# A change to a kernel

A Trainium2 kernel in raw Bass. Each change is traced through the code before it is run; then its result is given, and at the end why.

## The inputs

From the reference program:

~~~python
kernel_name = 'mk_seq_postln_d2_jaxref_r8_927d2f'
~~~

The reference program's inputs, by name, type and shape:

~~~text
L0_attn_x: float32 [4, 512, 256]
L0_attn_wq: float32 [256, 2048]
L0_attn_w_down: float32 [256, 128]
L0_attn_w_up: float32 [128, 4096]
L0_attn_wo: float32 [2048, 256]
L0_ffn_W_router: float32 [256, 8]
L0_ffn_W_gate: float32 [256, 688]
L0_ffn_W_up: float32 [256, 688]
L0_ffn_W_down: float32 [688, 256]
L0_ffn_sA_gate: float32 [256, 8]
L0_ffn_sB_gate: float32 [8, 688]
L0_ffn_sA_up: float32 [256, 8]
L0_ffn_sB_up: float32 [8, 688]
L0_ffn_sA_down: float32 [688, 8]
L0_ffn_sB_down: float32 [8, 256]
L0_ffn_A_gate: float32 [8, 256, 8]
L0_ffn_B_gate: float32 [8, 8, 688]
L0_ffn_A_up: float32 [8, 256, 8]
L0_ffn_B_up: float32 [8, 8, 688]
L0_ffn_A_down: float32 [8, 688, 8]
L0_ffn_B_down: float32 [8, 8, 256]
L0_ffn_expert_bias: float32 [8]
L1_attn_Wq: float32 [256, 2048]
L1_attn_Wk: float32 [256, 2048]
L1_attn_Wv: float32 [256, 2048]
L1_attn_Wo: float32 [2048, 256]
L1_attn_bo: float32 [256]
L1_ffn_gate_w: float32 [64, 256]
L1_ffn_w_gate: float32 [64, 256, 176]
L1_ffn_w_up: float32 [64, 256, 176]
L1_ffn_w_down: float32 [64, 176, 256]
L1_ffn_sw_gate: float32 [256, 352]
L1_ffn_sw_up: float32 [256, 352]
L1_ffn_sw_down: float32 [352, 256]
~~~

## The kernel

This version passes the check below. Parts that the changes do not touch are left out, as marked.

~~~python
from contextlib import ExitStack
import numpy as np
import concourse.bass as bass
from concourse import mybir
ALU = mybir.AluOpType
ACT = mybir.ActivationFunctionType
AX_X = mybir.AxisListType.X
F32 = mybir.dt.float32
F32R = mybir.dt.float32r
BF16 = mybir.dt.bfloat16
U32 = mybir.dt.uint32
P = 128
BATCH, T, D = 4, 512, 256
TOK = BATCH * T
TILES = TOK // P
TPB = T // P
KD = D // P
HEADS, DH = 16, 128
PAIRS = HEADS // 2
STEPS = 2 * BATCH
EPS = 1e-5
F0, E0, R0 = 688, 8, 8
NL = (1 + E0) * R0
NA = E0 + 2 * NL
FT0 = 6
F0S = [(i * 115, 115) for i in range(4)] + [(460, 114), (574, 114)]
M0 = 115
# ... lines 28 to 43 left out
def program(nc, io, out):
    ctx = ExitStack()
    with ctx:
# ... lines 47 to 51 left out
        ps = ctx.enter_context(nc.psum_tensor("ps", [P, 8, 512], F32))
        BS, BA, BW, BO = 0, 2, 4, 7
        def place(name, kb, shape, dt=F32):
            with ExitStack() as stack:
                if kb:
                    stack.enter_context(nc.sbuf_tensor(name + "_below", [P, int(kb * 256)], F32))
                return stack.enter_context(nc.sbuf_tensor(name, shape, dt))
# ... lines 59 to 64 left out
        xT = [place(f"xT{h}", 20 + 16 * h, [P, KD, TOK], F32R) for h in range(2)]
        cT = [place(f"cT{h}", 52 + 8 * h, [P, TOK], F32R) for h in range(2)]
        c_tok = [place("c_tok0", 68, [P, BATCH, TPB - 1, DH], F32R), place("c_tok1", 199, [P, BATCH, TPB - 1, DH], F32R)]
        causal = place("causal", 74, [P, T], BF16)
        c_end = place("c_end", 170, [P, BATCH, DH])
        rope = place("rope_sb", 76, [P, 2, T])
        wq_in = place("wq_in", 80, [P, KD, 2 * DH])
        wk_in = place("wk_in", 82, [P, 2 * DH])
# ... lines 73 to 78 stand in the diff
        nm = place("nm", 153.25, [P, 2, TPB])
        rs = place("rs", 153.5, [P, 2, TPB])
        rinv = place("rinv", 153.75, [P, 2, TPB])
        wd_in = place("wd_in", 154, [P, KD, DH])
# ... lines 83 to 98 stand in the diff
        ldn = place("ldn", 140, [NL, D])
        gu = [place(f"gu{h}", 20 + 11 * h, [P, KD, 2, F0], F32R) for h in range(2)]
        lb = [place(f"lb{h}", 42 + 5.5 * h, [NL, 2, F0], F32R) for h in range(2)]
        la = [place(f"la{h}", 53 + 1.25 * h, [P, KD, NA], F32R) for h in range(2)]
        x1T = [[place(f"x1T{i}{h}", at + 4 * h, [P, KD, T], F32R) for h in range(2)] for i, at in enumerate((60, 102))]
        xaT = [place(f"xaT{h}", 56 + 12 * h, [NL, 2, T], F32R) for h in range(2)]
        gated = [place(f"gated{h}", 72 + 2 * h, [M0, T]) for h in range(2)]
        hidT = place("hidT", 76, [M0, FT0, T])
        hid_low = place("hid_low", 76, [M0, FT0, T], F32R)
        hid_high = [place(f"hid_high{j}", at, [M0, 2, T], F32R) for j, at in enumerate((170, 186, 154))]
        haT = place("haT", 88, [NL, T])
        xa = place("xa", 90, [P, TPB, 2 * NL])
        ha = place("ha", 92.5, [P, TPB, NL])
# ... lines 112 to 177 left out
        same = place("same", 40, [P, GROUPS, P], F32R)
# ... lines 179 to 207 left out
        ks_dram = nc.dram_tensor("ks_dram", [2, CH], F32, kind="Internal").ap()
        bo_sb = place("bo_sb", 18, [P, D])
        ones = place("ones", 19, [P, 1])
        x_in = [sem(f"x_in{b}") for b in range(BATCH)]
        wd_loaded, wvo_loaded = sem("wd_loaded"), sem("wvo_loaded")
        wq_loaded, wk_loaded = sem("wq_loaded"), sem("wk_loaded")
        zeroed, consts_ready = sem("zeroed"), sem("consts_ready")
        x_turned, xhi_ready, xlo_ready = sem("x_turned"), sem("xhi_ready"), sem("xlo_ready")
# ... lines 216 to 221 stand in the diff
        wq_hi, wq_lo, wk_hi, wk_lo = sem("wq_hi"), sem("wq_lo"), sem("wk_hi"), sem("wk_lo")
        proj_ready, products_ready, roped = sem("proj_ready"), sem("products_ready"), sem("roped")
        scores_ready, negmax_ready, probs_ready = sem("scores_ready"), sem("negmax_ready"), sem("probs_ready")
# ... lines 225 to 230 stand in the diff
        gw_turned, consts4 = sem("gw_turned"), sem("consts4")
        x3_ready, x3_turned, x3hi_ready, x3lo_ready = sem("x3_ready"), sem("x3_turned"), sem("x3hi_ready"), sem("x3lo_ready")
        logits4, nmx4_ready, exp4, scored = sem("logits4"), sem("nmx4_ready"), sem("exp4"), sem("scored")
        gate4_ready, gated4_ready, hid4_ready = sem("gate4_ready"), sem("gated4_ready"), sem("hid4_ready")
        marked_ready, marked_turned, kept_ready, slots_turned = (
            sem("marked_ready"), sem("marked_turned"), sem("kept_ready"), sem("slots_turned"))
        down4, shared_done = sem("down4"), sem("shared_done")
# ... lines 238 to 245 left out
        sums_loaded_first = (16, 32, 16 * PAIRS, 16 * PAIRS)
# ... lines 247 to 280 left out
        hidhi_ready, hidhi_first = pt_copied, 4 * STEPS * PAIRS
        hidlo_ready, hidlo_first = ptlo_ready, 3 * STEPS * PAIRS
        x2_ready, x2hi_ready, x2lo_ready = sem("x2_ready"), sem("x2hi_ready"), sem("x2lo_ready")
        LOOK = 4
        PROJECTIONS = STEPS * PAIRS
# ... lines 286 to 306 left out
        w0_pieces = [([h[:, k, w, :] for h in gu], gu_in[:, k, w, :]) for k in range(KD) for w in range(2)]
# ... lines 308 to 319 left out
        def _(sp):
            for b in range(BATCH):
                sp.dma_start(acc[:, b * TPB:(b + 1) * TPB, :], x_dram[b]).then_inc(x_in[b], 16)
            def load_pair(g):
                wait_past(sp, wq_lo, g)
                sp.dma_start(wq_in[:], wq_dram[:, :, bass.ds(g * (2 * DH), 2 * DH)]).then_inc(wq_loaded, 16)
                wait_past(sp, wk_lo, g)
                sp.dma_start(wk_in[:].rearrange("p (h d) -> p h d", h=2),
                             wup_dram[:, bass.ds(g * 2, 2), 0, :]).then_inc(wk_loaded, 16)
            load_pair(0)
            sp.dma_start(rope[:], io["rope"].rearrange("w p t -> p w t")).then_inc(rope_loaded, 16)
            sp.dma_start(wv[:], wup_dram[:, :, 1, :]).then_inc(wvo_loaded, 16)
# ... lines 332 to 338 stand in the diff
                for w, name in enumerate(("gate", "up")):
                    sp.dma_start(lb_in[0:R0, w, :], io["L0_ffn_sB_" + name]).then_inc(lb_loaded, 16)
                    sp.dma_start(lb_in[R0:NL, w, :], io["L0_ffn_B_" + name].rearrange("e r n -> (e r) n")).then_inc(lb_loaded, 16)
                sp.dma_start(la_in[:, :, 0:E0], io["L0_ffn_W_router"].rearrange("(k p) n -> p k n", p=P)).then_inc(la_loaded, 16)
                for w, name in enumerate(("gate", "up")):
                    at = E0 + w * NL
                    sp.dma_start(la_in[:, :, at:at + R0], io["L0_ffn_sA_" + name].rearrange("(k p) n -> p k n", p=P)).then_inc(la_loaded, 16)
                    for k in range(KD):
                        sp.dma_start(la_in[:, k, at + R0:at + NL].rearrange("p (e r) -> p e r", r=R0),
                                     io["L0_ffn_A_" + name].rearrange("e (k p) r -> k p e r", p=P)[k]).then_inc(la_loaded, 16)
            for lo, hi, size in ((0, 4, 115), (4, 6, 114)):
                inner = slice(F0S[lo][0], F0S[hi - 1][0] + size)
                sp.dma_start(dn[0:size, lo:hi, 0:D],
                             io["L0_ffn_W_down"][inner, :].rearrange("(i p) n -> p i n", p=size)).then_inc(dn_loaded, 16)
                sp.dma_start(dn[0:size, lo:hi, D:D + R0],
                             io["L0_ffn_sA_down"][inner, :].rearrange("(i p) n -> p i n", p=size)).then_inc(dn_loaded, 16)
                for i in range(lo, hi):
                    sp.dma_start(dn[0:size, i, D + R0:D + NL].rearrange("p (e r) -> p e r", r=R0),
# ... lines 357 to 360 left out
            sp.wait_ge(roped, 4 * STEPS * PAIRS)
            load_small()
            sp.dma_start(bo_sb[:], io["L1_attn_bo"].rearrange("(a e) -> a e", a=1).broadcast_to([P, D])).then_inc(dn_loaded, 16)
            sp.wait_ge(acc_added, 4 * STEPS * PAIRS)
            sp.dma_start(ldn[0:R0, :], io["L0_ffn_sB_down"]).then_inc(dn_loaded, 16)
            sp.dma_start(ldn[R0:NL, :], io["L0_ffn_B_down"].rearrange("e r n -> (e r) n")).then_inc(dn_loaded, 16)
            def load_chunk(c):
                cols = bass.ds(c * CH, CH)
# ... lines 369 to 374 left out
                sp.dma_start(wo3_in[:], wo3_dram[:, bass.ds(c * PPC, PPC), :]).then_inc(wo3_loaded, 16)
# ... lines 376 to 445 left out
        def _(pool):
# ... lines 447 to 457 left out
            def rotate(dst, b, idx, parity, scores_before):
                pool.wait_ge(products_ready, 2 * idx + 2)
                if scores_before is not None:
                    pool.wait_ge(scores_ready, scores_before)
                byc, bys = prod[parity]
                for h in range(2):
                    r = slice(64 * h, 64 * h + 64)
                    nc.gpsimd.tensor_tensor(dst[0:64, h, b, :], byc[r, 0, :], bys[r, 1, :],
                                            ALU.subtract).then_inc(roped, 1)
                    nc.gpsimd.tensor_tensor(dst[64:128, h, b, :], bys[r, 0, :], byc[r, 1, :],
                                            ALU.add).then_inc(roped, 1)
# ... lines 469 to 475 stand in the diff
                    b = (n + LOOK) // 2 % BATCH
                    if last and n == 2:
                        pool.wait_ge(roped, 4 * (g * STEPS + LOOK + n))
                        root(1)
                        pool.wait_ge(rstd_ready, 1)
# ... lines 481 to 487 stand in the diff
            pair(PAIRS - 1, False, True)
            def x2_rest(b):
                pool.wait_ge(x2hi_ready, b + 1)
                t = slice(b * TPB, b * TPB + TPB)
                nc.gpsimd.memset(x2[0][:, t, D - 1:D].bitcast(F32), 1.0).then_inc(x2_ones, 1)
# ... lines 493 to 498 stand in the diff
            x2_rest(0)
            pool.wait_ge(acc_added, 4 * STEPS * PAIRS)
            pool3_done = [0, 0]
            def halve(whole, hi, lo, ready, between=None):
                one = ones[0:whole.shape[0], :]
                if len(whole.shape) == 3:
                    one = one.rearrange("p (a n) -> p a n", a=1)
# ... lines 506 to 510 left out
                nc.gpsimd.tensor_tensor(lo, whole, hi.bitcast(F32), ALU.subtract).then_inc(ready, 1)
# ... lines 512 to 516 left out
            def halve_wk3(c, between=None):
# ... lines 518 to 520 left out
                else:
                    o = [w[:, bass.ds(c - 1, 1), :, :].rearrange("p c k n -> p (c k) n") for w in wk3_later]
                halve(wk3_in[:], o[0], o[1], wk3_ready, between)
            def centre_wv3(c):
                pool.wait_ge(wv3_loaded, 32 * c + 32)
                nc.gpsimd.tensor_tensor(wv3[:], wv3_in[:], wv_end[:].rearrange("p (a n) -> p a n", a=1).broadcast_to([P, KD, CH]),
                                        ALU.subtract).then_inc(wv3_ready, 1)
# ... lines 528 to 557 left out
            def chunk3(c, first, last):
                for b in range(BATCH):
                    n = c * BATCH + b
                    for i in range(TPB):
# ... lines 562 to 565 left out
                        if not (first and b == 0 and i == 0):
# ... lines 567 to 621 left out
            for s in range(GROUPS):
                nc.gpsimd.indirect_dma_start(out=xg[:, s, :], out_offset=None, in_=rows_dram,
                                             in_offset=bass.IndirectOffsetOnAxis(ap=gidx[:, s:s + 1], axis=0)).then_inc(gathered[s // 4], 16)
            pool.wait_ge(sidx_ready, 1)
            for s in range(SCATTERED):
# ... lines 627 to 633 left out
                nc.gpsimd.indirect_dma_start(out=sums_dram, out_offset=bass.IndirectOffsetOnAxis(ap=sidx[:, s:s + 1], axis=0),
# ... lines 635 to 638 left out
        def _(act):
            def copy(o, i):
                return nc.scalar.activation(o, i, ACT.Copy)
            def split_wq(g):
                act.wait_ge(wq_loaded, 16 * g + 16)
                nc.scalar.activation(wq[0][:], wq_in[:], ACT.Copy, scale=SCALE).then_inc(wq_hi, 1)
            def split_wk(g):
                act.wait_ge(wk_loaded, 16 * g + 16)
                copy(wk[0][:], wk_in[:]).then_inc(wk_hi, 1)
            def x_halves(b):
                for k in range(KD):
                    act.wait_ge(x_turned, 2 * b + k + 1)
                    copy(xT[0][:, k, b * T:(b + 1) * T], ps[:, 2 * b + k, :]).then_inc(xhi_ready, 1)
# ... lines 652 to 657 stand in the diff
            x_halves(0)
            act.wait_ge(wd_loaded, 16)
            copy(wd[0][:], wd_in[:]).then_inc(wd_hi, 1)
            x_halves(1)
            x_halves(2)
            c_halves(0)
            x_halves(3)
            for b in range(1, BATCH):
                c_halves(b)
            split_wq(0)
            split_wk(0)
            for b in range(BATCH):
                act.wait_ge(c_turned, b + 1)
                copy(c_tok[0][:, b, :, :], ps[:, 4 + b, 0:(TPB - 1) * P].rearrange("p (i l) -> p i l", i=TPB - 1))
                copy(c_end[:, b, :], ps[:, 4 + b, (TPB - 1) * P:T]).then_inc(ctok_ready, 1)
            for j in range(4):
                act.wait_ge(wv_turned, j + 1)
                copy(wvT[:, 4 * j:4 * j + 4, :], ps[:, (0, 1, 4, 5)[j], :].rearrange("p (i l) -> p i l", i=4)).then_inc(wvT_ready, 1)
# ... lines 676 to 681 stand in the diff
                    act.wait_ge(proj_ready, PROJECTIONS)
                if n == 5:
                    act.wait_ge(la_loaded, 8 * 16)
                if n == 6:
                    act.wait_ge(lb_loaded, 64)
                for m in w0_hi_at[n]:
                    halves, whole = w0_pieces[m]
                    copy(halves[0], whole).then_inc(w0_hi, 1)
            def x1_halves(b):
                for k in range(KD):
                    act.wait_ge(x1_turned, b * KD + (k + 1))
                    copy(x1T[b % 2][0][:, k, :], ps[:, x1_bank(b) + k, :]).then_inc(x1hi_ready, 1)
            def step(g, n, first, last):
                s = g * STEPS + n
                start = first and n == 0
                hh = n % 2
                def exps(i):
                    act.wait_ge(negmax_ready, 4 * s + i + 1)
                    if not (first and n < 2) and i == 0:
                        act.wait_ge(transposed, 3 * s - 3)
                    off = P * (i * (i + 1) // 2)
                    nc.scalar.activation(probs[hh][:, off:off + (i + 1) * P], ps[:, BS + i % 2, 0:(i + 1) * P], ACT.Exp,
                                         bias=nm[:, hh, i:i + 1], scale=-1.0,
                                         accum_out=rs[:, hh, i:i + 1]).then_inc(probs_ready, 1)
                exps(0)
# ... lines 707 to 712 stand in the diff
                if n == 3 and not last:
                    act.wait_ge(proj_ready, s + LOOK)
                    split_wq(g + 1)
                if n == 4 and not last:
                    act.wait_ge(proj_ready, s + LOOK)
                    split_wk(g + 1)
                act.wait_ge(transposed, 3 * s + 1)
                if not start:
                    act.wait_ge(pv_done, s)
                copy(pT[:, 0, 0:2 * P], ps[:, BW + 2, 0:2 * P])
                copy(pT[:, 1, P:2 * P], ps[:, BW + 2, 2 * P:3 * P]).then_inc(pt_copied, 1)
                act.wait_ge(transposed, 3 * s + 2)
                copy(pT[:, :, 2 * P:3 * P], ps[:, BW, 0:3 * P].rearrange("p (k q) -> p k q", q=P)).then_inc(pt_copied, 1)
# ... lines 726 to 731 stand in the diff
                    ffn_weights_halves(n)
            def pair(g, first, last):
                for n in range(STEPS):
                    step(g, n, first, last)
            pair(0, True, False)
            with act.Fori(1, PAIRS - 1) as g:
                pair(g, False, False)
# ... lines 739 to 744 stand in the diff
                                     ACT.Sigmoid).then_inc(sig_ready, 1)
            def xa_halves(b):
                for w in range(2):
                    act.wait_ge(xa_turned, b * 2 + (w + 1))
                    copy(xaT[0][:, w, :], ps[0:NL, xa_bank(b) + w, :]).then_inc(xahi_ready, 1)
            def x2_halves(b, bank):
                for k in range(KD):
                    act.wait_ge(x2_turned, b * KD + (k + 1))
                    copy(x2T[b][0][:, k, :], ps[:, bank + k, :]).then_inc(x2Thi_ready, 1)
            def x2_rows(b):
                act.wait_ge(x2_ready, b * TPB + TPB)
                t = bass.ds(b * TPB, TPB)
                copy(x2[0][:, t, 0:D - 1], acc[:, t, 0:D - 1]).then_inc(x2hi_ready, 1)
            def dn_halves(j):
                act.wait_ge(dn_loaded, 13 * 16)
                if j:
                    act.wait_ge(acc_added, 4 * STEPS * PAIRS)
                if j == 0:
                    copy(dn_high[0][:], dn[:, 0:3, :]).then_inc(dn_hi, 1)
                else:
                    copy(dn_high[1][:, 0:1, :], dn[:, 3:4, :])
                    copy(dn_high[1][0:114, 1:3, :], dn[0:114, 4:6, :]).then_inc(dn_hi, 1)
            def ffn0(b, last):
                for m, (f, size) in enumerate(F0S):
                    act.wait_ge(gate_ready, b * FT0 + (m + 1))
                    if m >= 2:
                        act.wait_ge(hid_ready, b * FT0 + (m - 1))
                    nc.scalar.activation(gated[m % 2][0:size, :], ps[0:size, m % 2, :], ACT.Silu).then_inc(gated_ready, 1)
                    act.wait_ge(hid_ready, b * FT0 + (m + 1))
                    copy(hid_high[m // 2][0:size, m % 2, :], hidT[0:size, m, :]).then_inc(hidhi_ready, 1)
# ... lines 775 to 781 left out
                    scores0(b + 1)
                    xa_halves(b + 1)
                else:
                    x2_halves(1, 4)
                    x2_halves(2, 4)
                act.wait_ge(ha_turned, b + 1)
                copy(haT[:], ps[0:NL, 6, :]).then_inc(haT_ready, 1)
                if not last:
# ... lines 790 to 795 stand in the diff
                ffn0(b, b == BATCH - 1)
            def relu(o, i):
                return nc.scalar.activation(o, i, ACT.Relu)
            def keys(n, p, bank=1):
                act.wait_ge(k_ready, 4 * n + (p + 1))
                if p == 0 and not (isinstance(n, int) and n == 0):
                    act.wait_ge(g_ready, 2 * n)
                relu(k3[0][:, p, :], ps[:, bank, :]).then_inc(khi_ready, 1)
            def grams(n, half):
                for k in (1, 0):
# ... lines 806 to 809 left out
                    copy(g3[:, k, :], ps[:, 2 + k, :]).then_inc(g_copied, 1)
# ... lines 811 to 813 left out
            def turned(u):
# ... lines 815 to 817 left out
                copy(qn3[0][:], ps[:, 4, :].rearrange("p (j t) -> p j t", j=PPC)).then_inc(qnhi_ready, 1)
            def x3_halves(b):
                for k in range(KD):
                    act.wait_ge(x3_turned, b * KD + (k + 1))
                    copy(x3T[b][0][:, k, :], ps[:, x3_bank(b, k), :]).then_inc(x3hi_ready, 1)
            def chunk3(c, first, last):
                for b in range(BATCH):
                    n = c * BATCH + b
                    for i in range(TPB):
                        u = c * (BATCH * TPB) + (b * TPB + i)
                        start = first and b == 0
# ... lines 829 to 836 left out
                        if i == 0:
# ... lines 838 to 840 left out
                            for h in range(2):
                                r = slice(64 * h, 64 * h + 64)
                                copy(kvT[0][r, :, r], ps[r, 2, :].rearrange("p (j e) -> p j e", j=PPC)[:, :, r]).then_inc(kvhi_ready, 1)
                        if i == 1:
                            for k in range(2):
# ... lines 846 to 848 left out
                                copy(kvo[0][:, 2 * k:2 * k + 2, :], ps[:, 3 + 2 * k, :].rearrange("p (j n) -> p j n", j=2)
                                     ).then_inc(kvohi_ready, 1)
                        if not (start and i == 0):
                            turned(u - 1)
# ... lines 853 to 856 left out
                        if i == 3 and last and b == 2:
                            act.wait_ge(sw_loaded, 5 * 16)
                            act.wait_ge(gw_turned, 1)
                            copy(gwT[0][:], ps[:, 5, 0:KD * E1].rearrange("p (k e) -> p k e", k=KD)).then_inc(sw_hi, 1)
                            act.wait_ge(q_ready, (BLOCKS - 1) * TPB)
                            copy(sw[0][:], sw_in[:]).then_inc(sw_hi, 1)
# ... lines 863 to 874 left out
            turned(BLOCKS * TPB - 1)
# ... lines 876 to 894 left out
            def shared_rows(b, h):
# ... lines 896 to 898 left out
                copy(o, ps[:, shared_bank(b, h), :].rearrange("p (i n) -> p i n", i=2)).then_inc(shared_done, 1)
# ... lines 900 to 919 left out
            def turned_rows(s):
# ... lines 921 to 923 left out
                copy(xsT[s % 2][:], ps[:, 0, 0:KD * P].rearrange("p (k n) -> p k n", k=KD)).then_inc(xsT_ready, 1)
# ... lines 925 to 942 left out
            for s in range(GROUPS):
                act.wait_ge(hE_turned, s + 1)
                copy(hET[:], ps[0:IH, 0, 0:2 * P].rearrange("p (k n) -> p k n", k=2)).then_inc(hET_ready, 1)
# ... lines 946 to 966 left out
        def _(dve):
            def rest(o, whole, hi):
                return nc.vector.tensor_tensor(o, whole, hi.bitcast(F32), ALU.subtract)
            def split_wq(g):
                dve.wait_ge(wq_hi, g + 1)
                nc.vector.scalar_tensor_tensor(out=wq[1][:], in0=wq_in[:], scalar=SCALE, in1=wq[0][:].bitcast(F32),
                                               op0=ALU.mult, op1=ALU.subtract).then_inc(wq_lo, 1)
# ... lines 974 to 976 left out
            def products(idx, parity, early):
                dve.wait_ge(proj_ready, idx + 1)
                if not early:
                    dve.wait_ge(roped, 4 * idx - 4)
# ... lines 981 to 1008 left out
            for idx in range(LOOK - 1):
                products(idx, idx % 2, idx < 2)
# ... lines 1011 to 1019 left out
            def tiles(b):
                return [acc[:, bass.ds(b * TPB + i, 1), :] for i in range(TPB)]
            def statistics(tiles, n):
# ... lines 1023 to 1030 left out
                if n is not None:
                    dve.wait_ge(rstd_ready, n)
            def step(g, n, first, last):
                s = g * STEPS + n
# ... lines 1035 to 1043 left out
                if n <= STEPS - LOOK or not last:
                    products(s + (LOOK - 1), (n + 1) % 2, False)
                top(2)
                top(3)
                if not (first and n == 0):
                    add(s - 1, (n - 1) % STEPS)
# ... lines 1050 to 1052 left out
                rest(pT_low[:, 0, 0:2 * P], ps[:, BW + 2, 0:2 * P], pT[:, 0, 0:2 * P])
                rest(pT_low[:, 1, P:2 * P], ps[:, BW + 2, 2 * P:3 * P], pT[:, 1, P:2 * P]).then_inc(ptlo_ready, 1)
                for i in (2, 3):
                    dve.wait_ge(pt_copied, 4 * s + 2 * i - 2)
                    q = slice(i * P, (i + 1) * P)
                    rest(pT_low[:, :, q], ps[:, BW + i - 2, 0:3 * P].rearrange("p (k q) -> p k q", q=P), pT[:, :, q]).then_inc(ptlo_ready, 1)
# ... lines 1059 to 1062 left out
                if last:
# ... lines 1064 to 1066 left out
                    if n == 3:
                        dve.wait_ge(rstd_ready, 1)
                        for i, a in enumerate(tiles(0)):
                            nc.vector.tensor_scalar(a, a, meanvar[:, i, 0:1], rstd[:, i:i + 1],
                                                    ALU.subtract, ALU.mult).then_inc(x1_ready, 1)
                    if n == 6:
                        x1_rests(0)
                    if n in w0_lo_at:
                        for m in w0_lo_at[n]:
                            halves, whole = w0_pieces[m]
                            dve.wait_ge(w0_hi, w0_first + m + 1)
                            rest(halves[1], whole, halves[0]).then_inc(w0_lo, 1)
# ... lines 1079 to 1082 left out
            def add(s, n):
                b, hh = n // 2, n % 2
                dve.wait_ge(rinv_ready, s + 1)
                for i in range(TPB):
                    dve.wait_ge(out_ready, 2 * s + i // 2 + 1)
# ... lines 1088 to 1090 left out
                    nc.vector.scalar_tensor_tensor(out=a, in0=ps[:, BW + i // 2, (i % 2) * D:(i % 2 + 1) * D],
                                                   scalar=rinv[:, hh, i:i + 1], in1=a,
                                                   op0=ALU.mult, op1=ALU.add).then_inc(acc_added, 1)
            def pair(g, first, last):
                for n in range(STEPS):
                    step(g, n, first, last)
            pair(0, True, False)
            with dve.Fori(1, PAIRS - 1) as g:
                pair(g, False, False)
            pair(PAIRS - 1, False, True)
            def norm1(b):
                statistics(tiles(b), 2 * b)
                dve.wait_ge(x1_turned, 2 * b)
                for i, a in enumerate(tiles(b)):
                    nc.vector.tensor_scalar(x1s[:, i, :], a, meanvar[:, i, 0:1], rstd[:, i:i + 1],
                                            ALU.subtract, ALU.mult).then_inc(x1_ready, 1)
                for i, a in enumerate(tiles(b)):
                    link(nc.vector.tensor_scalar(a, a, meanvar[:, i, 0:1], rstd[:, i:i + 1], ALU.subtract, ALU.mult))
# ... lines 1109 to 1147 left out
            def xa_rests(b):
                for w in range(2):
                    dve.wait_ge(xahi_ready, b * 2 + (w + 1))
                    rest(xaT[1][:, w, :], ps[0:NL, xa_bank(b) + w, :], xaT[0][:, w, :]).then_inc(xalo_ready, 1)
# ... lines 1152 to 1155 left out
            def norm2(b):
                for i, a in enumerate(tiles(b)):
                    nc.vector.tensor_scalar(a, a, meanvar[:, i, 0:1], rstd[:, i:i + 1],
                                            ALU.subtract, ALU.mult).then_inc(x2_ready, 1)
# ... lines 1160 to 1163 left out
            def hid_rest(b, m):
                size = F0S[m][1]
                dve.wait_ge(hidhi_ready, hidhi_first + b * FT0 + (m + 1))
                rest(hid_low[0:size, m, :], hidT[0:size, m, :], hid_high[m // 2][0:size, m % 2, :]).then_inc(hidlo_ready, 1)
            def dn_rest(j):
                dve.wait_ge(dn_hi, dn_first + j + 1)
                if j == 0:
                    rest(dn_low[:, 0:3, :], dn[:, 0:3, :], dn_high[0][:]).then_inc(dn_lo, 1)
                else:
                    rest(dn_low[:, 3:4, :], dn[:, 3:4, :], dn_high[1][:, 0:1, :])
                    rest(dn_low[0:114, 4:6, :], dn[0:114, 4:6, :], dn_high[1][0:114, 1:3, :]).then_inc(dn_lo, 1)
            def ffn0(b, last):
                for m, (f, size) in enumerate(F0S):
                    dve.wait_ge(gated_ready, b * FT0 + (m + 1))
# ... lines 1178 to 1194 left out
                hid_rest(b, FT0 - 1)
# ... lines 1196 to 1200 left out
                for i in range(TPB):
# ... lines 1202 to 1205 left out
                    nc.vector.tensor_tensor(ha[:, i, :].rearrange("p (e r) -> p e r", r=R0),
                                            ps[:, i, D:D + NL].rearrange("p (e r) -> p e r", r=R0),
# ... lines 1208 to 1224 left out
            add(STEPS * PAIRS - 1, STEPS - 1)
            xa_rests(0)
            dve.wait_ge(acc_added, 4 * STEPS * PAIRS)
            for b in range(BATCH):
                ffn0(b, b == BATCH - 1)
            def relu_rest(o, whole, hi):
                return nc.vector.scalar_tensor_tensor(out=o, in0=whole, scalar=0.0, in1=hi.bitcast(F32),
                                                      op0=ALU.max, op1=ALU.subtract)
# ... lines 1233 to 1235 left out
            def turned(u):
# ... lines 1237 to 1242 left out
            def statistics16(b, source, between=None):
                for t in range(b * TPB, b * TPB + TPB):
                    if between is not None and t == b * TPB + TPB // 2:
# ... lines 1246 to 1253 left out
            def rows4(b):
                dve.wait_ge(rstd_ready, b + 9)
                for i in range(TPB):
                    t = b * TPB + i
                    nc.vector.tensor_scalar(rows[b][:, i, 0:D], acc[:, t, :], meanvar16[:, t, 0:1], rstd16[:, t:t + 1],
                                            ALU.subtract, ALU.mult).then_inc(x3_ready, 1)
# ... lines 1260 to 1267 left out
            def chunk3(c, first, last):
                for b in range(BATCH):
                    n = c * BATCH + b
                    for i in range(TPB):
                        u = c * (BATCH * TPB) + (b * TPB + i)
                        start = first and b == 0
# ... lines 1274 to 1296 left out
                        if not (start and i == 0):
                            turned(u - 1)
# ... lines 1299 to 1314 left out
                        if first and b == 1 and i == 1:
# ... lines 1316 to 1337 left out
            turned(BLOCKS * TPB - 1)
# ... lines 1339 to 1451 left out
            def rest_of_outputs(s):
                dve.wait_ge(y_scaled, s + 1)
                nc.vector.scalar_tensor_tensor(out=y_rest[s % 2][:], in0=ps[:, 3, 0:D], scalar=wslot[:, s:s + 1], in1=y_in[s % 2][:],
                                               op0=ALU.mult, op1=ALU.subtract).then_inc(y_rest_ready, 1)
# ... lines 1456 to 1517 left out
            def last_tiles():
                b = BATCH - 1
                dve.wait_ge(rstd_ready, 13 + b)
                for t in range(b * TPB, b * TPB + TPB):
                    nc.vector.tensor_scalar(fin[:, t, :], fin[:, t, :], meanvar16[:, t, 0:1], rstd16[:, t:t + 1],
                                            ALU.subtract, ALU.mult).then_inc(last_done, 1)
# ... lines 1524 to 1531 left out
        def _(pe):
# ... lines 1533 to 1536 left out
            def turn_x(b):
                pe.wait_ge(x_in[b], 16)
                for k in range(KD):
# ... lines 1540 to 1542 left out
                    last.then_inc(x_turned, 1)
# ... lines 1544 to 1560 left out
            for b in range(BATCH):
# ... lines 1562 to 1569 left out
                last.then_inc(c_turned, 1)
            def project(which, b, idx, g):
                if not (isinstance(idx, int) and idx == 0):
                    pe.wait_ge(products_ready, 2 * idx)
# ... lines 1574 to 1592 left out
            def multiply_wv_wo(j):
                pe.wait_ge(wvT_ready, max(j // 2 + 1, (1, 1, 1, 2, 3, 4, 1, 1)[j]))
                if j >= 6:
                    pe.wait_ge(u_copied, j - 5)
                for i in range(2):
                    last = pe.matmul(ps[:, (6, 7, 0, 1, 4, 5, 6, 7)[j], i * D:(i + 1) * D], wvT[:, 2 * j + i, :],
                                     wo[:, 2 * j + i, :], start=True, stop=True)
                last.then_inc(u_ready, 1)
            project(0, 0, 0, 0)
            turn_wv()
            multiply_wv_wo(0)
            for idx in range(1, LOOK):
                project(idx % 2, idx // 2, idx, 0)
                for j in range(3 * idx - 2, min(3 * idx + 1, 8)):
                    multiply_wv_wo(j)
            pe.wait_ge(u_copied, 4)
            def pv_and(s, n):
# ... lines 1610 to 1616 stand in the diff
                                  start=k == 0 and h == 0, stop=False)
                pe.wait_ge(pt_copied, 4 * s + 4)
                pe.matmul(ps[:, BO, 3 * P:T], c_end[:, b, :], pT_end[:], start=False, stop=False)
                pe.wait_ge(ptlo_ready, 3 * s + 3)
                for k in range(TPB - 1):
                    last = pe.matmul(ps[:, BO, k * P:T], c_tok[0][:, b, k, :], pT_low[:, k, k * P:T],
# ... lines 1623 to 1632 stand in the diff
                pe.wait_ge(x1_ready, b * TPB + TPB)
                if b:
                    pe.wait_ge(xalo_ready, b * 2)
                rows_in = x1s if b else acc
                for k in range(KD):
                    for i in range(TPB):
                        last = pe.transpose(ps[:, x1_bank(b) + k, i * P:(i + 1) * P], rows_in[:, i, k * P:(k + 1) * P], ident[:])
                    last.then_inc(x1_turned, 1)
            def step(g, n, first, last_pair):
                s = g * STEPS + n
                b, hh = n // 2, n % 2
                before = (s - 1, g if n else g - 1, (n - 1) % STEPS)
                def scores(i):
                    if not (first and n == 0 and i < 2):
                        pe.wait_ge(probs_ready, 4 * s + i - 1)
                    bank = BS + i % 2
                    pe.matmul(ps[:, bank, 0:(i + 1) * P], qT[:, hh, b, i * P:(i + 1) * P], kT[:, hh, b, 0:(i + 1) * P],
                              start=True, stop=True).then_inc(scores_ready, 1)
                pe.wait_ge(roped, g * (4 * STEPS) + 4 * (2 * b + 2))
                scores(0)
                scores(1)
                if not (first and n == 0):
# ... lines 1655 to 1660 stand in the diff
                    project((n + LOOK) % 2, (n + LOOK) // 2 % BATCH, s + LOOK, g if n + LOOK < STEPS else g + 1)
                if n == 6 and last_pair:
                    pe.wait_ge(products_ready, 2 * PROJECTIONS)
                    turn_x1(0)
                for i in range(TPB):
                    pe.wait_ge(probs_ready, 4 * s + i + 1)
                    if first and n == 0 and i == 0:
                        pe.wait_ge(u_copied, 8)
                    if not (first and n == 0):
# ... lines 1670 to 1673 left out
                    bank = BW + (2, 2, 0, 1)[i]
                    for k in range(i + 1):
                        at = k if i != 1 else k + 1
                        off = P * (i * (i + 1) // 2 + k)
                        last = pe.transpose(ps[:, bank, at * P:(at + 1) * P], probs[hh][:, off:off + P], ident[:])
                    if i:
                        last.then_inc(transposed, 1)
            def pair(g, first, last):
# ... lines 1682 to 1687 stand in the diff
            def first_products(b):
                pe.wait_ge(x1lo_ready, b * KD + KD)
                if b:
                    pe.wait_ge(xa_ready, b * TPB)
                for i in range(TPB):
                    for k in range(KD):
                        last = mm3(ps[:, logits_bank(b) + i // 2, (i % 2) * NA:(i % 2 + 1) * NA],
                                   lambda a: x1T[b % 2][a][:, k, i * P:(i + 1) * P], lambda c: la[c][:, k, :], k == 0, k == KD - 1)
                last.then_inc(logits_ready, 1)
            def turn_xa(b):
                pe.wait_ge(xa_ready, b * TPB + TPB)
                pe.wait_ge(x1lo_ready, b * KD + KD)
                for w in range(2):
                    for i in range(TPB):
                        last = pe.transpose(ps[0:NL, xa_bank(b) + w, i * P:(i + 1) * P], xa[:, i, w * NL:(w + 1) * NL], ident[:])
# ... lines 1703 to 1715 left out
            def ffn0(b, first, last_one):
# ... lines 1717 to 1724 left out
                for m in range(2):
                    for w in range(2):
                        if not first:
                            pe.wait_ge(ffn_added, (b - 1) * TPB + 2 * w + m + 1)
                        if not (first and w):
                            base(m, w)
                pe.wait_ge(xalo_ready, b * 2 + 2)
                for m in range(FT0):
                    if m >= 2:
                        pe.wait_ge(hid_ready, b * FT0 + (m - 1))
# ... lines 1735 to 1747 left out
                if first:
                    pe.wait_ge(dn_loaded, 13 * 16)
                    pe.wait_ge(dn_lo, dn_first + 2)
                pe.wait_ge(hidhi_ready, hidhi_first + b * FT0 + FT0)
                for i in range(TPB):
# ... lines 1753 to 1756 left out
                    for m, (f, size) in enumerate(F0S):
                        rows_in = hid_high[m // 2][0:size, m % 2, t]
                        pe.matmul(ps[:, i, 0:D + NL], rows_in, dn_high[m // 3][0:size, m % 3, :], start=m == 0, stop=False)
                        pe.matmul(ps[:, i, 0:D + NL], rows_in, dn_low[0:size, m, :], start=False, stop=False)
                    if i == 0:
                        pe.wait_ge(hidlo_ready, hidlo_first + b * FT0 + FT0)
                    for m, (f, size) in enumerate(F0S):
                        last = pe.matmul(ps[:, i, 0:D + NL], hid_low[0:size, m, t], dn_high[m // 3][0:size, m % 3, :],
                                         start=False, stop=m == FT0 - 1)
# ... lines 1766 to 1769 left out
                for i in range(TPB):
                    last = pe.transpose(ps[0:NL, 6, i * P:(i + 1) * P], ha[:, i, :], ident[:])
                last.then_inc(ha_turned, 1)
                pe.wait_ge(haT_ready, b + 1)
                for i in range(TPB):
                    pe.matmul(ps[:, i, 0:D], haT[:, i * P:(i + 1) * P], ldn[:], start=False, stop=True,
                              skip_group_check=True).then_inc(ffn_ready, 1)
            pe.wait_ge(w0_lo, w0_first + 3)
            first_products(0)
            pv_and(STEPS * PAIRS - 1, STEPS - 1)
            pe.wait_ge(w0_lo, w0_first + 5)
            base_products(0, 0, 1)
            project_out(STEPS * PAIRS - 1, PAIRS - 1, STEPS - 1)
            base_products(0, 1, 1)
            turn_xa(0)
            pe.wait_ge(w0_lo, w0_first + 6)
# ... lines 1786 to 1794 left out
            def keys(n, c, b, p, bank=1):
# ... lines 1796 to 1799 left out
                for k in range(KD):
                    last = mm3(ps[:, bank, :], lambda a: x2T[b][a][:, k, t],
                               lambda h: wk3_first[h][:, k, :] if at_first else wk3_later[h][:, bass.ds(c - 1, 1), k, :],
# ... lines 1803 to 1816 left out
            def key_values(n):
                pe.wait_ge(g_copied, 2 * n + 2)
                for p in range(PPC):
                    for k in (1, 0):
                        for h in range(2):
                            j = slice(p * P + 64 * h, p * P + 64 * h + 64)
                            last = pe.matmul(ps[64 * h:64 * h + 64, 2, j], wv3[:, k, j], g3[:, k, j],
                                             start=k == 1, stop=k == 0, skip_group_check=True)
# ... lines 1825 to 1869 left out
            def chunk3(c, first, last):
                for b in range(BATCH):
                    n = c * BATCH + b
                    for i in range(TPB):
                        u = c * (BATCH * TPB) + (b * TPB + i)
                        start = first and b == 0
# ... lines 1876 to 1910 left out
                        if i == 3 and not (last and b == 3):
                            if first and b < 3:
# ... lines 1913 to 1948 left out
            def turn_slots():
                pe.wait_ge(kept_ready, 1)
                pe.wait_ge(consts4, 3)
                for x in range(4):
                    last = pe.matmul(ps[32 * x:32 * x + 32, 3, 2 * P:2 * P + GROUPS], kept[:], lanes[:, x, :], start=True, stop=True,
                                     skip_group_check=True)
# ... lines 1955 to 2007 left out
            def gate_up(s):
# ... lines 2009 to 2011 left out
                for k in range(KD):
                    for x in range(4):
                        r = slice(32 * x, 32 * x + 32)
                        last = pe.matmul(ps[r, 1, 0:2 * I1], xsT[s % 2][:, k, r], eg[s % RING][:, x, :, k, :],
                                         start=k == 0, stop=k == KD - 1, skip_group_check=True)
# ... lines 2017 to 2023 left out
            def down(s):
# ... lines 2025 to 2027 left out
                for k in range(2):
                    for x in range(4):
                        r = slice(32 * x, 32 * x + 32)
                        last = pe.matmul(ps[r, 3, 0:D], hET[:, k, r], ed[s % RING][:, x, k, :],
                                         start=k == 0, stop=k == 1, skip_group_check=True)
# ... lines 2033 to 2054 left out
            def shared_of_second(j):
# ... lines 2056 to 2059 left out
                pe.matmul(ps[:, last_banks[1][j], :], ident[:], acc[:, t:t + 2, :].rearrange("p i n -> p (i n)"),
                          start=True, stop=True, skip_group_check=True)
# ... lines 2062 to 2081 left out
            def last_rows(b):
# ... lines 2083 to 2089 left out
                for i in range(TPB):
# ... lines 2091 to 2094 left out
                    for h in range(2):
                        for j, part in enumerate((y_in[h], y_rest[h])):
                            last = pe.matmul(o, onehot[h][:, t * P:(t + 1) * P], part[:], start=b == 0 and h == j == 0,
                                             stop=h == j == 1, skip_group_check=b == 1)
# ... lines 2099 to 2130 left out
~~~

## The check

Each version is built for the chip and then run in the instruction-level simulator with its race detector on. The run must end, and the outputs must be finite and agree with the reference within bounds. A version can fail by a data race, a semaphore race, a deadlock, NaN or inf, wrong values, a read of memory that it has not written, or a refusal by the build. The simulator fills memory that was never written with NaN and refuses most reads of bytes that still belong to an earlier tile. The race detector takes semaphore waits and drains, with what follows from them, as order. Queue order serves between TensorE's matmuls and transposes, except in the row-tile case below; on another engine it does not order a compute instruction's write after an earlier compute instruction's read, whatever the distance. It also counts as data races, when nothing orders them, two engines on one PSUM bank and 32-partition quadrant, reads included; two matmuls from different row tiles of one tiling mode into one bank and quadrant; and two Pool instructions in which different Q7 cores both read or both write the same 16 partitions, the cores being counted from each operand's start partition. A wait on an engine's compute instruction covers its earlier compute instructions. Most reads of SBUF or PSUM bytes last written under another tensor's name are refused, padding included.

## Change 1, to the kernel above

~~~diff
--- before.py
+++ after.py
@@ -73,6 +73,8 @@
         wq = [place(f"wq{h}", 83 + 2 * h, [P, KD, 2 * DH], F32R) for h in range(2)]
         wk = [place(f"wk{h}", 87 + h, [P, 2 * DH], F32R) for h in range(2)]
         U = place("U", 89, [P, HEADS, D])
+        U_low = place("U_low", 89, [P, HEADS, D], F32R)
+        U_high = place("U_high", 174, [P, HEADS, D], F32R)
         qT = place("qT", 105, [P, 2, BATCH, T])
         kT = place("kT", 121, [P, 2, BATCH, T])
         prod = [[place(f"prod{i}{j}", 137 + 8 * i + 4 * j, [P, 2, T]) for j in range(2)] for i in range(2)]
@@ -83,16 +85,18 @@
         wd = [place(f"wd{h}", 155 + h, [P, KD, DH], F32R) for h in range(2)]
         wv = place("wv", 157, [P, HEADS, DH])
         wvT = place("wvT", 191, [P, HEADS, DH])
-        wo = place("wo", 173, [P, HEADS, D])
+        wo = place("wo", 174, [P, HEADS, D])
         identr = place("identr", 207, [P, P], F32R)
         probs = [place(f"probs{i}", 154 + 5 * i, [P, 10 * P]) for i in range(2)]
         pT = place("pT", 164, [P, TPB - 1, T], F32R)
-        pT_low = place("pT_low", 185, [P, TPB - 1, T], F32R)
+        pT_low = place("pT_low", 191, [P, TPB - 1, T], F32R)
         pT_end = place("pT_end", 207, [P, P])
-        oT = place("oT", 172, [P, T])
-        gu_in = place("gu_in", 174, [P, KD, 2, F0])
+        oT_high = place("oT_high", 172, [P, T], F32R)
+        oT_low = place("oT_low", 197, [P, T], F32R)
+        oT = place("oT", 197, [P, T])
+        gu_in = place("gu_in", 89, [P, KD, 2, F0])
         lb_in = place("lb_in", 137, [NL, 2, F0])
-        dn = place("dn", 191, [M0, FT0, D + NL])
+        dn = place("dn", 174, [M0, FT0, D + NL])
         la_in = place("la_in", 143, [P, KD, NA])
         dn_low = place("dn_low", 191, [M0, FT0, D + NL], F32R)
         dn_high = [place(f"dn_high{j}", at, [M0, FT0 // 2, D + NL], F32R) for j, at in enumerate((198.6875, 150))]
@@ -216,6 +220,7 @@
         wd_hi, wd_lo = sem("wd_hi"), sem("wd_lo")
         w0_hi, w0_lo, w0_first = wd_hi, wd_lo, 1
         dn_hi, dn_lo, dn_first = wd_hi, wd_lo, 7
+        olo_ready, olo_first = x_turned, KD * BATCH
         c_ready, chi_ready, clo_ready, ctok_ready = sem("c_ready"), sem("chi_ready"), sem("clo_ready"), sem("ctok_ready")
         c_turned, rope_loaded = sem("c_turned"), sem("rope_loaded")
         wv_turned, wvT_ready, u_ready, u_copied = sem("wv_turned"), sem("wvT_ready"), sem("u_ready"), sem("u_copied")
@@ -225,6 +230,8 @@
         scores_seen = sem("scores_seen")
         ptlo_ready = sem("ptlo_ready")
         transposed, pt_copied, pv_done, ot_copied = sem("transposed"), sem("pt_copied"), sem("pv_done"), sem("ot_copied")
+        uhi_ready, uhi_first = u_copied, HEADS // 2
+        ulo_ready, ulo_first = c_turned, BATCH
         out_ready, acc_added, rinv_ready = sem("out_ready"), sem("acc_added"), sem("rinv_ready")
         stored = sem("stored")
         sw_loaded, sw_hi, sw_lo = sem("sw_loaded"), sem("sw_hi"), sem("sw_lo")
@@ -332,7 +339,7 @@
             sp.dma_start(wo[:], wo_dram).then_inc(wvo_loaded, 16)
             with sp.Fori(1, PAIRS) as g:
                 load_pair(g)
-            sp.wait_ge(u_ready, 8)
+            sp.wait_ge(out_ready, 2 * STEPS * (PAIRS - 2))
             for w, name in enumerate(("gate", "up")):
                 sp.dma_start(gu_in[:, :, w, :], io["L0_ffn_W_" + name].rearrange("(k p) n -> p k n", p=P)).then_inc(gu_loaded, 16)
             def load_small():
@@ -469,7 +476,19 @@
             def root(n):
                 pool.wait_ge(var_ready, n)
                 nc.gpsimd.tensor_tensor(rstd[:], vareps[:], halfp[:], ALU.pow).then_inc(rstd_ready, 1)
+            def u_rest(j, turned):
+                pool.wait_ge(roped, 4 * turned)
+                pool.wait_ge(uhi_ready, uhi_first + j + 1)
+                nc.gpsimd.tensor_tensor(U_low[:, 2 * j:2 * j + 2, :], U[:, 2 * j:2 * j + 2, :],
+                                        U_high[:, 2 * j:2 * j + 2, :].bitcast(F32), ALU.subtract).then_inc(ulo_ready, 1)
+            def o_rest(s, turned):
+                pool.wait_ge(roped, 4 * turned)
+                pool.wait_ge(ot_copied, 2 * s + 2)
+                nc.gpsimd.tensor_tensor(oT_low[:], oT[:], oT_high[:].bitcast(F32), ALU.subtract).then_inc(olo_ready, 1)
             for idx in range(LOOK):
+                if idx == LOOK - 1:
+                    u_rest(0, idx)
+                    pool.wait_ge(ulo_ready, ulo_first + 1)
                 rotate((qT, kT)[idx % 2], idx // 2, idx, idx % 2, None)
             def pair(g, first, last):
                 for n in range(STEPS - LOOK if last else STEPS):
@@ -481,7 +500,11 @@
                     before = g * (4 * STEPS) + 4 * (2 * (n // 2) - 2)
                     if first and n < STEPS - LOOK:
                         before = None
+                    o_rest(g * STEPS + n, g * STEPS + (LOOK + n))
+                    pool.wait_ge(olo_ready, olo_first + g * STEPS + (n + 1))
                     rotate((qT, kT)[n % 2], b, g * STEPS + (LOOK + n), n % 2, before)
+                    if first and n < HEADS // 2 - 1:
+                        u_rest(n + 1, LOOK + n + 1)
             pair(0, True, False)
             with pool.Fori(1, PAIRS - 1) as g:
                 pair(g, False, False)
@@ -493,6 +516,8 @@
                 nc.gpsimd.memset(x2[1][:, t, D - 1:D].bitcast(F32), 0.0).then_inc(x2_ones, 1)
                 nc.gpsimd.tensor_tensor(x2[1][:, t, 0:D - 1], acc[:, t, 0:D - 1], x2[0][:, t, 0:D - 1].bitcast(F32),
                                         ALU.subtract).then_inc(x2lo_ready, 1)
+            for s in range(PROJECTIONS - LOOK, PROJECTIONS):
+                o_rest(s, PROJECTIONS)
             pool.wait_ge(roped, 4 * PROJECTIONS)
             root(2)
             root(3)
@@ -652,6 +677,9 @@
             def c_halves(b):
                 act.wait_ge(c_ready, b + 1)
                 copy(cT[0][:, b * T:(b + 1) * T], ps[:, b, :]).then_inc(chi_ready, 1)
+            def u_high(j):
+                act.wait_ge(u_copied, 8 + j)
+                copy(U_high[:, 2 * j:2 * j + 2, :], U[:, 2 * j:2 * j + 2, :]).then_inc(uhi_ready, 1)
             nc.scalar.dma_start(wd_in[:], io["L0_attn_w_down"].rearrange("(k p) n -> p k n", p=P)).then_inc(wd_loaded, 16)
             act.wait_ge(consts_ready, 5)
             copy(identr[:], ident[:]).then_inc(consts_ready, 1)
@@ -676,6 +704,7 @@
             for j in range(8):
                 act.wait_ge(u_ready, j + 1)
                 copy(U[:, 2 * j:2 * j + 2, :], ps[:, (6, 7, 0, 1, 4, 5, 6, 7)[j], :].rearrange("p (i l) -> p i l", i=2)).then_inc(u_copied, 1)
+            u_high(0)
             def ffn_weights_halves(n):
                 if n == 4:
                     act.wait_ge(gu_loaded, 32)
@@ -707,6 +736,7 @@
                 exps(1)
                 if not start:
                     act.wait_ge(pv_done, s)
+                    copy(oT_high[:], ps[:, BO, :]).then_inc(ot_copied, 1)
                     copy(oT[:], ps[:, BO, :]).then_inc(ot_copied, 1)
                 exps(2)
                 exps(3)
@@ -726,6 +756,8 @@
                 act.wait_ge(transposed, 3 * s + 3)
                 copy(pT[:, :, 3 * P:4 * P], ps[:, BW + 1, 0:3 * P].rearrange("p (k q) -> p k q", q=P)).then_inc(pt_copied, 1)
                 copy(pT_end[:], ps[:, BW + 1, 3 * P:4 * P]).then_inc(pt_copied, 1)
+                if first and n < HEADS // 2 - 1:
+                    u_high(n + 1)
                 if last and n == 6:
                     x1_halves(0)
                 if last and n in w0_hi_at:
@@ -739,6 +771,8 @@
             pair(PAIRS - 1, False, True)
             def scores0(b):
                 act.wait_ge(logits_ready, b + 1)
+                if b == 0:
+                    act.wait_ge(w0_lo, w0_first + 6)
                 bank = logits_bank(b)
                 nc.scalar.activation(sig[:].rearrange("p (k i) e -> p k i e", k=2),
                                      ps[:, bank:bank + 2, 0:2 * NA].rearrange("p k (i c) -> p k i c", i=2)[:, :, :, 0:E0],
@@ -790,6 +824,7 @@
                     x2_rows(b)
             scores0(0)
             act.wait_ge(pv_done, STEPS * PAIRS)
+            copy(oT_high[:], ps[:, BO, :]).then_inc(ot_copied, 1)
             copy(oT[:], ps[:, BO, :]).then_inc(ot_copied, 1)
             xa_halves(0)
             for b in range(BATCH):
@@ -1610,7 +1645,7 @@
                 b = n // 2
                 pe.wait_ge(pt_copied, 4 * s + 3)
                 if not isinstance(s, int) or s > 0:
-                    pe.wait_ge(ot_copied, s)
+                    pe.wait_ge(ot_copied, 2 * s)
                 for k in range(TPB - 1):
                     for h in range(2):
                         pe.matmul(ps[:, BO, k * P:T], c_tok[h][:, b, k, :], pT[:, k, k * P:T],
@@ -1623,10 +1658,17 @@
                                      start=False, stop=k == TPB - 2)
                 last.then_inc(pv_done, 1)
             def project_out(s, g, n):
-                pe.wait_ge(ot_copied, s + 1)
+                pe.wait_ge(ot_copied, 2 * s + 1)
                 for i in range(TPB):
-                    last = pe.matmul(ps[:, BW + i // 2, (i % 2) * D:(i % 2 + 1) * D], oT[:, i * P:(i + 1) * P],
-                                     U[:, bass.ds(2 * g + n % 2, 1), :], start=True, stop=True)
+                    for part in (U_high, U_low):
+                        pe.matmul(ps[:, BW + i // 2, (i % 2) * D:(i % 2 + 1) * D], oT_high[:, i * P:(i + 1) * P],
+                                  part[:, bass.ds(2 * g + n % 2, 1), :], start=i % 2 == 0 and part is U_high, stop=False,
+                                  skip_group_check=True)
+                pe.wait_ge(olo_ready, olo_first + s + 1)
+                for i in range(TPB):
+                    last = pe.matmul(ps[:, BW + i // 2, (i % 2) * D:(i % 2 + 1) * D], oT_low[:, i * P:(i + 1) * P],
+                                     U_high[:, bass.ds(2 * g + n % 2, 1), :], start=False, stop=True,
+                                     skip_group_check=True)
                     if i % 2:
                         last.then_inc(out_ready, 1)
             def turn_x1(b):
@@ -1655,6 +1697,8 @@
                     pv_and(before[0], before[2])
                 scores(2)
                 scores(3)
+                if first and n == 1:
+                    pe.wait_ge(ulo_ready, ulo_first + 1)
                 if not (first and n == 0):
                     project_out(*before)
                 if n + LOOK < STEPS or not last_pair:
@@ -1682,6 +1726,7 @@
                 for n in range(STEPS):
                     step(g, n, first, last)
             pair(0, True, False)
+            pe.wait_ge(ulo_ready, ulo_first + HEADS // 2)
             with pe.Fori(1, PAIRS - 1) as g:
                 pair(g, False, False)
             pair(PAIRS - 1, False, True)
~~~

### Trace

1. Hunks in order.
- Placement: U_low on U's bytes; U_high at 174; wo 173 to 174; pT_low 185 to 191; oT_high at 172; oT and oT_low at 197; gu_in 174 to 89; dn 191 to 174.
- Semaphores: olo_ready aliases x_turned from 8; uhi_ready aliases u_copied from 8; ulo_ready aliases c_turned from 4.
- SP: the wait before gu_in becomes out_ready 96.
- Pool: u_rest and o_rest, called among the rotates and in the tail.
- ACT: u_high; two BO copies per step; a w0_lo wait in scores0(0).
- PE: ot_copied counts doubled; project_out makes three products; two ulo waits.

2. Spans in KiB: U, U_low 89–105; U_high and wo 174–190; wvT 191–199; pT_low 191–197; oT, oT_low 197–199; oT_high 172–174; c_end 170–172; gu_in (11008 B) 89–99.75; dn and dn_low (7872 B) 174–181.69 and 191–198.69; dn_high0 198.69–202.53. Nothing new passes 207. The overlaps now need orders.

3. Does U_high overwrite wo while PE reads it? ACT's u_high(0) follows its own `act.wait_ge(u_ready, j + 1)` for j=7, the last multiply_wv_wo. The same wait precedes pT_low over wvT: DVE's first pT_low write follows an ACT copy into pT, whose values it subtracts, and ACT is past u_ready 8 by then. The exact DVE wait (1050–1052) is unseen, though `pt_copied, 4 * s + 2 * i - 2` is printed for i=2,3. oT at 197 is first written at ACT step 1, later still.

4. u_copied rises only on ACT: 8, then 9 to 16. u_high(j) waits 8+j, which also orders its read of U after the write. Pool's u_rest(j) waits 9+j, then reads U and U_high and writes U_low in place, element on element. Every later reader uses the name U_low. For j=7: ACT step 6, uhi 16, ulo 12.

5. Can aliased counts be met by the wrong engine? c_turned reaches 4 from PE; Pool adds only after uhi 9, which lies after ACT's `act.wait_ge(c_turned, b + 1)` loop. x_turned reaches 8 from PE; Pool adds only after ot_copied 2, long after x_halves. The increment groups are ordered, and no printed wait can be met by either of two increments. Aliases in lines 238–280 are unseen.

6. U_low before PE reads it: pair 0 uses heads 0 and 1, so j=0 suffices; PE waits 5 at n=1, before project_out(0). Heads 2 and 3 begin with project_out(8), in pair 1, after `pe.wait_ge(ulo_ready, ulo_first + HEADS // 2)`, 12. Closed by that line.

7. gu_in over U and U_low: out_ready 96 means steps 0–47, pairs 0–5, heads 0–11. gu_in's 10.75 KiB covers heads 0–10. dn covers U_high heads 0–7 and is loaded after the same wait. Heads 12–15 sit at 101–105 and 186–190, untouched. Pool's accesses are covered since PE waited on ulo 12 first.

8. Pool cores: rotates read and write at start partition 64 as well as 0, so their core-to-partition map differs from a 128-partition instruction. The Trainium skill says consecutive Pool instructions are no barrier. o_rest(s) waits roped 4(LOOK+s), exactly the rotates issued so far (s=0: 16; s=30: 136; s=59: 252); a wait on olo precedes the next rotate and covers an intervening u_rest too. u_rest(0,3) waits roped 12 and is itself waited on. The tail waits 256. Neighbouring u_rest, o_rest and root share one core map.

9. Deadlock in the steady loop? Take step s=10. PE issues scores 0 and 1, needing rotates through 11; rotate 11 follows o_rest(7), fed by ACT step 8. Then pv_and(9), scores 2 and 3, project_out(9), which needs olo 8+10. o_rest(9) follows rotate 12, whose products come at DVE step 9 and projection at PE step 8. o_rest(9) also needs ot_copied 20 from ACT step 10, which needs exps 0 and 1 and pv_done 10, all issued before project_out(9). No edge points forward.
First trips: u_rest(0) needs multiply_wv_wo(7), which follows project(3) needing products_ready 6, from products 0–2, needing roped 4 only. Pool has finished rotates 0–2 by then. Inside pair 0, u_rest(n+1) needs ACT's end of step n, which needs olo(n-1), earlier on Pool. Both close.

10. The tail: o_rest(60..63) now stands before root(2). ot_copied 128 needs scores0(0) (logits_ready and w0_lo 7) and pv_done 64. The printed w0_lo increments lie in DVE's last-pair steps, whose printed rstd wait is 1, met by root(1) before the tail. So if DVE waits for rstd 2 after its pair, Pool still gets past o_rest(63). project_out(63) gets olo 72. Does ACT's new w0_lo wait need something after itself? The w0_hi copies are in `ffn_weights_halves(n)`, inside the pair; no cycle shows.

11. oT buffers: ACT writes oT_high(s) after pv_done s+1. PE issued pv_and(s) after project_out(s-1), which waited olo(s-1), so PE's and Pool's reads of s-1 are complete. pv_and(s) waits ot_copied 2s, both copies of s-1. project_out waits 2s+1 for oT_high alone, and Pool waits 2s+2 for both. The counts agree for s=0, 1 and 63.

12. PSUM: does `start=i % 2 == 0 and part is U_high` lose a half bank? In bank 4, i=0 with U_high clears all bits and writes columns 0–255; U_low adds. For i=1 the bits of columns 256–511 are clear, so U_high overwrites and U_low adds; the oT_low pass adds to both. No other matmul enters banks 4 and 5 in between. This is the first idiom that the Trainium skill gives for groups sharing a bank (PSUM page). out_ready rises on odd i in the last loop only, after that bank's final writes. Earlier readers of those banks are covered by pt_copied and ptlo_ready waits in pv_and. The operands are all F32R, and 3 products keep precision.

13. Later overlaps. dn_high0 touches oT_low at 198.69 and dn_low touches 197–198.69. The printed ACT code calls dn_halves nowhere outside ffn0's unprinted lines, so it follows ACT's gate_ready wait, issued on PE after project_out(63). hid_high0 over oT_high and hid_high1 over U_high heads 12–15 follow the same wait. xa (90–92.25) lies on gu_in: ACT's `act.wait_ge(w0_lo, w0_first + 6)` precedes sig_ready, ordering a writer that waits for sig. The xa writer's lines are left out, as are buffers of lines 112–177 that might lie on dn's new 174–181.69. haT and ha on 88–94 come later, in ffn0.

14. Weighing: no printed line yields a fault. The riskiest new access is gu_in written over live U_low, closed by `sp.wait_ge(out_ready, 2 * STEPS * (PAIRS - 2))`; next is xa over gu_in, closed by the w0_lo wait as far as printed. What remains open is unseen placement and aliasing. The forecast is a pass; if it failed, a data race around gu_in or dn would be likeliest.

Verdict before the run: it passes the check (chance of passing: 77 in 100).

### Result

The version passed the check. It also gave the right result on a Trainium2 chip.

## Why change 1 passed

A near version failed with a data race:

~~~text
RaceCondition: Serialization hazard (Pool instruction with Q7 core 0 reading SBUF partitions 64-79 then Pool instruction with Q7 core 4 reading SBUF partitions 64-79): the earlier instruction is Pool instruction #24 and engine Pool is only synchronized with Pool instructions through #16 when the current instruction issues; two Q7 cores both reading, or both writing, the same 16 SBUF partitions at the same time can corrupt data and hang the Pool engine (seen on trn2 hardware). Make the Pool engine wait for the earlier instruction's completion before it issues the current one.
Earlier instruction:
[cut]
~~~

From that version to this one:

~~~diff
--- before.py
+++ after.py
@@ -477,14 +477,17 @@
                 pool.wait_ge(var_ready, n)
                 nc.gpsimd.tensor_tensor(rstd[:], vareps[:], halfp[:], ALU.pow).then_inc(rstd_ready, 1)
-            def u_rest(j):
+            def u_rest(j, turned):
+                pool.wait_ge(roped, 4 * turned)
                 pool.wait_ge(uhi_ready, uhi_first + j + 1)
                 nc.gpsimd.tensor_tensor(U_low[:, 2 * j:2 * j + 2, :], U[:, 2 * j:2 * j + 2, :],
                                         U_high[:, 2 * j:2 * j + 2, :].bitcast(F32), ALU.subtract).then_inc(ulo_ready, 1)
-            def o_rest(s):
+            def o_rest(s, turned):
+                pool.wait_ge(roped, 4 * turned)
                 pool.wait_ge(ot_copied, 2 * s + 2)
                 nc.gpsimd.tensor_tensor(oT_low[:], oT[:], oT_high[:].bitcast(F32), ALU.subtract).then_inc(olo_ready, 1)
             for idx in range(LOOK):
                 if idx == LOOK - 1:
-                    u_rest(0)
+                    u_rest(0, idx)
+                    pool.wait_ge(ulo_ready, ulo_first + 1)
                 rotate((qT, kT)[idx % 2], idx // 2, idx, idx % 2, None)
             def pair(g, first, last):
@@ -498,8 +501,9 @@
                     if first and n < STEPS - LOOK:
                         before = None
-                    o_rest(g * STEPS + n)
+                    o_rest(g * STEPS + n, g * STEPS + (LOOK + n))
+                    pool.wait_ge(olo_ready, olo_first + g * STEPS + (n + 1))
                     rotate((qT, kT)[n % 2], b, g * STEPS + (LOOK + n), n % 2, before)
-                    if first and n:
-                        u_rest(n)
+                    if first and n < HEADS // 2 - 1:
+                        u_rest(n + 1, LOOK + n + 1)
             pair(0, True, False)
             with pool.Fori(1, PAIRS - 1) as g:
@@ -514,5 +518,5 @@
                                         ALU.subtract).then_inc(x2lo_ready, 1)
             for s in range(PROJECTIONS - LOOK, PROJECTIONS):
-                o_rest(s)
+                o_rest(s, PROJECTIONS)
             pool.wait_ge(roped, 4 * PROJECTIONS)
             root(2)
~~~

The near version broke in Pool's queue, where subtractions over all 128 partitions now stand among the rotates. `rotate` reads `byc[r, 0, :]` and `bys[r, 1, :]` with `r` starting at 64, so Q7 core 0 reads partitions 64–79; `u_rest` and `o_rest` start at partition 0, so core 4 reads them. The GPSIMD page says consecutive Pool instructions are no barrier between cores. The deciding rule is the message's: two cores both reading the same 16 partitions need a completion wait between them.

The message names #24 and synchronization through #16, but the printouts of both instructions are cut. The pair is likely rotate 2's last instruction and `u_rest(0)`. The only printed chain behind `uhi_ready` reaches rotates through `dve.wait_ge(roped, 4 * idx - 4)`; for `idx` 2 that is 4, rotate 0 alone. Rotate 2 ends eight instructions later, matching 16 and 24.

`pool.wait_ge(roped, 4 * turned)` with `turned` 3 asks for 12, covering rotates 0–2. In the opposite direction, `pool.wait_ge(ulo_ready, ulo_first + 1)` holds rotate 3, and the `olo_ready` wait holds each later rotate, also covering the `u_rest` queued before that `o_rest`. The tail waits for 256, all rotates. The diff also queues each `u_rest` after the first one step earlier, which by itself adds no wait. A version with only some of these waits was not run.

The trace in hindsight. Step 8 decided it: it raised the differing core maps and closed both directions with roped 12, 16, 136, 252 and 256 and the waits on `ulo_ready` and `olo_ready`, all of which recount. Step 3's first `pT_low` write, step 5's further aliases, and step 13's `xa` writer, `dn_halves` calls and buffers under `dn` rested on left-out lines. The pass settles, for the simulator's check, step 14's doubts over `gu_in` and `dn`; the correct chip output is a separate result for that run.

To carry over. When a full-partition Pool instruction is placed among Pool instructions whose operands start at partition 64, check for a completion wait in both directions, even where the two only read or touch unrelated buffers.
